# Rescheduling of a raw-Bass gated attention and ternary-FFN block: load order, deeper attention pipeline, split weight sums, work moved between engines, early down-projections

A Trainium2 kernel in raw Bass, reviewed for correctness before it was run.

## The reference

~~~python
import numpy as np
import jax
import jax.numpy as jnp
def _softmax(x, axis=-1):
    return jax.nn.softmax(x, axis=axis)
def _gelu(x):
    return jax.nn.gelu(x, approximate=True)
def _silu(x):
    return jax.nn.silu(x)
def _sigmoid(x):
    return jax.nn.sigmoid(x)
def _layernorm(x, axis=-1, eps=1e-05):
    m = jnp.mean(x, axis=axis, keepdims=True)
    v = jnp.var(x, axis=axis, keepdims=True)
    return (x - m) / jnp.sqrt(v + eps)
def _scatter_add(tgt, idx, src, axis=0):
    return tgt.at[idx].add(src)
def _segment_sum(src, seg, n):
    return jax.ops.segment_sum(src, seg, n)
kernel_name = 'mk_flamingo_gated_d1_seqx_r8_b203c1'
def setup_inputs(seed: int=0):
    np.random.seed(seed)
    _w = jnp.asarray
    def _rec_inputs():
        import jax
        import jax.numpy as jnp
        _rk = jax.random.key(seed)
        x = -0.0005207 + 1.001 * jax.random.normal(jax.random.fold_in(_rk, 1), (8, 128, 256), jnp.float32)
        _lenS = 128 - jax.random.randint(jax.random.fold_in(_rk, 7), (8,), 0, max(1, 128 // 4) + 1, jnp.int32)
        _lenS2 = 128 - jax.random.randint(jax.random.fold_in(_rk, 8), (8,), 0, max(1, 128 // 4) + 1, jnp.int32)
        _ctx_2048P = jax.random.normal(jax.random.fold_in(_rk, 11), (8, 16, 256), jnp.float32)
        _ctx_2048c = jax.random.dirichlet(jax.random.fold_in(_rk, 511), 0.3 * jnp.ones((16,), jnp.float32), (8, 128))
        _ctx_2048t = jnp.einsum('bsk,bkd->bsd', _ctx_2048c, _ctx_2048P)
        _ctx_2048t = _ctx_2048t * jax.lax.rsqrt(jnp.mean(jnp.square(_ctx_2048t)) + 1e-12) * 0.953939
        ctx_2048 = -0.000514642 + 1.00011 * (_ctx_2048t + 0.3 * jax.random.normal(jax.random.fold_in(_rk, 611), (8, 128, 256), jnp.float32))
        _g = jax.random.normal(jax.random.fold_in(_rk, 9001), (2, 1), jnp.float32)
        _g = jnp.sign(_g) * jnp.maximum(jnp.abs(_g), 1.0) + (_g == 0) * 1.0
        g_xattn = _g[0]
        g_ffn = _g[1]
        return (x, ctx_2048, g_xattn, g_ffn)
    x, ctx_2048, g_xattn, g_ffn = _rec_inputs()
    def _L0_xattn_setup():
        import jax, jax.numpy as jnp
        import numpy as np
        from math import sqrt
        key = jax.random.key(seed)
        kq, kk, kv = jax.random.split(key, 3)
        B, D, N = (8, 128, 256)
        Q = jax.random.normal(kq, (B, D, N), dtype=jnp.float32)
        K = jax.random.normal(kk, (B, D, N), dtype=jnp.float32)
        V = jax.random.normal(kv, (B, D, N), dtype=jnp.float32)
        return {'Q': Q, 'K': K, 'V': V}
    _L0_xattn_all = _L0_xattn_setup()
    _L0_xattn_in = {k: v for k, v in _L0_xattn_all.items() if k in ()}
    del _L0_xattn_all
    def _L0_ffn_setup():
        import jax, jax.numpy as jnp
        import numpy as np
        EPS = 1e-08
        def _bit_quant(w):
            scale = jnp.maximum(jnp.mean(jnp.abs(w)), EPS)
            w_ternary = jnp.clip(jnp.round(w / scale), -1.0, 1.0)
            return w + jax.lax.stop_gradient(w_ternary - w)
        key = jax.random.key(seed)
        k = jax.random.split(key, 5)
        emb, dff = (256, 1024)
        B, S = (4, 256)
        x = jax.random.normal(k[0], (B, S, emb), dtype=jnp.float32)
        w1 = jax.random.normal(k[1], (dff, emb), dtype=jnp.float32) * 0.02
        b1 = jax.random.normal(k[2], (dff,), dtype=jnp.float32) * 0.02
        w2 = jax.random.normal(k[3], (emb, dff), dtype=jnp.float32) * 0.02
        b2 = jax.random.normal(k[4], (emb,), dtype=jnp.float32) * 0.02
        return {'x': x, 'w1': w1, 'b1': b1, 'w2': w2, 'b2': b2}
    _L0_ffn_all = _L0_ffn_setup()
    _L0_ffn_in = {k: v for k, v in _L0_ffn_all.items() if k in ('w1', 'b1', 'w2', 'b2')}
    del _L0_ffn_all
    return {'x': x, 'ctx_2048': ctx_2048, 'g_xattn': g_xattn, 'g_ffn': g_ffn, 'L0_ffn_w1': _L0_ffn_in['w1'], 'L0_ffn_b1': _L0_ffn_in['b1'], 'L0_ffn_w2': _L0_ffn_in['w2'], 'L0_ffn_b2': _L0_ffn_in['b2']}
def reference(x, ctx_2048, g_xattn, g_ffn, L0_ffn_w1, L0_ffn_b1, L0_ffn_w2, L0_ffn_b2):
    import jax
    import jax.numpy as jnp
    def _L0_xattn_ref(Q, K, V):
        import jax, jax.numpy as jnp
        import numpy as np
        from math import sqrt
        dk = Q.shape[1]
        x = jnp.einsum('bdn,bdm->bnm', Q, K) / sqrt(dk)
        score = jax.nn.sigmoid(x)
        out = jnp.einsum('bvn,bnm->bvm', V, score)
        return out
    def _L0_ffn_ref(x, w1, b1, w2, b2):
        import jax, jax.numpy as jnp
        import numpy as np
        EPS = 1e-08
        def _bit_quant(w):
            scale = jnp.maximum(jnp.mean(jnp.abs(w)), EPS)
            w_ternary = jnp.clip(jnp.round(w / scale), -1.0, 1.0)
            return w + jax.lax.stop_gradient(w_ternary - w)
        w1q = _bit_quant(w1)
        w2q = _bit_quant(w2)
        h = jnp.einsum('bsd,fd->bsf', x, w1q) + b1
        h = jax.nn.gelu(h, approximate=False)
        return jnp.einsum('bsf,df->bsd', h, w2q) + b2
    x = x + jnp.tanh(g_xattn[0]) * _L0_xattn_ref(_layernorm(x, axis=-1), ctx_2048, ctx_2048)
    x = x + jnp.tanh(g_ffn[0]) * _L0_ffn_ref(_layernorm(x, axis=-1), L0_ffn_w1, L0_ffn_b1, L0_ffn_w2, L0_ffn_b2)
    return x
_drawn_inputs = setup_inputs
def setup_inputs(seed=0):
    import zlib
    import numpy as np
    out = dict(_drawn_inputs(seed))
    spreads = {}
    factors = {'L0_ffn_b1': 38.022, 'L0_ffn_b2': 64.0}
    for name, (base, spread) in spreads.items():
        noise = np.random.default_rng([zlib.crc32(name.encode()), seed]).standard_normal(out[name].shape)
        drawn = base * np.exp(spread * noise) if base else spread * noise
        out[name] = jnp.asarray(drawn.astype(out[name].dtype))
    for name, factor in factors.items():
        out[name] = (out[name] * factor).astype(out[name].dtype)
    return out
~~~

## The kernel before

This version passed the check below.

~~~python
from contextlib import ExitStack
import concourse.bass as bass
from concourse import mybir
F32 = mybir.dt.float32
F32R = mybir.dt.float32r
BF16 = mybir.dt.bfloat16
ALU = mybir.AluOpType
ACT = mybir.ActivationFunctionType
P = 128
def flamingo_gated_block(
    nc: bass.Bass,
    x: bass.AP,
    ctx_kv: bass.AP,
    g_xattn: bass.AP,
    g_ffn: bass.AP,
    w1: bass.AP,
    b1: bass.AP,
    w2: bass.AP,
    b2: bass.AP,
    out: bass.AP,
):
    B, D, N = x.shape
    F = w1.shape[0]
    NC = N // P
    FC = F // P
    TOKENS = B * D
    PAIRS = B // 2
    GROUP = 512
    NG = TOKENS // GROUP
    BPG = GROUP // D
    HALF_W = FC // 2
    SM_SCALE = float(D) ** -0.5
    LN_EPS = 1e-5
    QUANT_EPS = 1e-8
    HALF_MEAN = 0.5 / (F * N)
    assert D == P and N == 2 * P and F % (2 * P) == 0 and TOKENS % GROUP == 0
    with ExitStack() as stack:
        def sb(name, shape, dt=F32):
            return stack.enter_context(nc.sbuf_tensor(name, shape, dt))
        def sem(name):
            return stack.enter_context(nc.semaphore(name))
        x_sb = sb("x_sb", [P, B, N])
        c_sb = sb("c_sb", [P, B, N])
        w1_sb = sb("w1_sb", [P, FC, N])
        w2_sb = sb("w2_sb", [P, NC, F])
        b1_sb = sb("b1_sb", [P, FC])
        b2_sb = sb("b2_sb", [P, N])
        gates = sb("gates", [P, 2])
        ident = sb("ident", [P, P])
        ident16 = sb("ident16", [P, P], BF16)
        ones = sb("ones", [P, P])
        neg_half = sb("neg_half", [P, B])
        stats1 = sb("stats1", [P, B, 6])
        mv1 = sb("mv1", [P, B, 2])
        var1 = sb("var1", [P, B])
        rstd1 = sb("rstd1", [P, B])
        q_sb = sb("q_sb", [P, B, N])
        ctxT = sb("ctxT", [P, B, NC, P])
        PR = 3
        probs = sb("probs", [P, PR, NC, N])
        tg = sb("tg", [P, 2])
        x1 = sb("x1", [P, B, N])
        stats2 = sb("stats2", [P, B, 6])
        mv2 = sb("mv2", [P, B, 2])
        var2 = sb("var2", [P, B])
        rstd2 = sb("rstd2", [P, B])
        z_sb = sb("z_sb", [P, B, N])
        zT_hi = sb("zT_hi", [P, NC, TOKENS], F32R)
        zT_lo = sb("zT_lo", [P, NC, TOKENS], F32R)
        w_abs = sb("w_abs", [P, F * N // P], BF16)
        row_abs = sb("row_abs", [P, 2])
        thr = sb("thr", [P, 2])
        neg_thr = sb("neg_thr", [P, 2])
        below = sb("below", [P, F * N // P], BF16)
        t1 = sb("t1", [P, FC, N], BF16)
        t2 = sb("t2", [P, NC, F], BF16)
        w1T = sb("w1T", [P, NC, FC, P], F32R)
        w2T = sb("w2T", [P, FC, N], F32R)
        GR = 3
        act = sb("act", [P, GR, GROUP])
        act_hi = sb("act_hi", [P, NG, FC, GROUP], F32R)
        act_lo = sb("act_lo", [P, NG, FC, GROUP], F32R)
        b2g = sb("b2g", [P, N])
        x1b = sb("x1b", [P, B, N])
        out_sb = q_sb
        banks = [stack.enter_context(nc.psum_tensor(f"bank{i}", [P, 512], F32)) for i in range(8)]
        score_ps = [banks[0], banks[1]]
        pv_ps = [banks[2], banks[3]]
        tr_ps = [banks[4], banks[5]]
        z_ps = [banks[6], banks[7], banks[6], banks[4]]
        mean_ps = banks[7]
        wt_ps = [banks[4], banks[5], banks[5], banks[4]]
        h_ps = [banks[0], banks[1], banks[6], banks[7]]
        NH = len(h_ps)
        o_ps = [banks[2], banks[3]]
        x_loads = [(0, 1), (1, 2), (2, 4), (4, 8)]
        load_of = [next(i for i, (a, b) in enumerate(x_loads) if a <= n < b) for n in range(B)]
        x_in = [sem(f"x_in{i}") for i in range(len(x_loads))]
        c_in = [sem(f"c_in{i}") for i in range(len(x_loads))]
        w1_in, w2_in = sem("w1_in"), sem("w2_in")
        g1_in, g2_in, b1_in, b2_in = sem("g1_in"), sem("g2_in"), sem("b1_in"), sem("b2_in")
        ident_zero, ident_one, ident_ready, const_ready = (
            sem("ident_zero"), sem("ident_one"), sem("ident_ready"), sem("const_ready"))
        stats1_done, mv1_done, var1_done, rstd1_done, q_done = (
            sem("stats1_done"), sem("mv1_done"), sem("var1_done"), sem("rstd1_done"), sem("q_done"))
        ctx_tr, ctxT_done = sem("ctx_tr"), sem("ctxT_done")
        scores_done, probs_done, pv_done = sem("scores_done"), sem("probs_done"), sem("pv_done")
        tg_done, x1_done = sem("tg_done"), sem("x1_done")
        stats2_done, mv2_done, var2_done, rstd2_done, z_done = (
            sem("stats2_done"), sem("mv2_done"), sem("var2_done"), sem("rstd2_done"), sem("z_done"))
        z_tr, zhi_done, zlo_done = sem("z_tr"), sem("zhi_done"), sem("zlo_done")
        abs_done, mean_done, thr_done = sem("abs_done"), sem("mean_done"), sem("thr_done")
        below_done, tern_done = sem("below_done"), sem("tern_done")
        w_tr, wT_done = sem("w_tr"), sem("wT_done")
        h_done, act_done, hi_done, lo_done = sem("h_done"), sem("act_done"), sem("hi_done"), sem("lo_done")
        b2g_done, x1b_done, o_done, out_done, stored = (
            sem("b2g_done"), sem("x1b_done"), sem("o_done"), sem("out_done"), sem("stored"))
        x_dram = x.rearrange("b d n -> d b n")
        c_dram = ctx_kv.rearrange("b d n -> d b n")
        out_dram = out.rearrange("b d n -> d b n")
        w1_dram = w1.rearrange("(p j) n -> p j n", j=FC)
        b1_dram = b1.rearrange("(p j) -> p j", j=FC)
        w2_dram = w2.rearrange("(c p) f -> p c f", p=P)
        block = stack.enter_context(nc.Block())
        @block.sync
        def _(sp):
            for i, (a, b) in enumerate(x_loads):
                sp.dma_start(x_sb[:, a:b, :], x_dram[:, a:b, :]).then_inc(x_in[i], 16)
                sp.dma_start(c_sb[:, a:b, :], c_dram[:, a:b, :]).then_inc(c_in[i], 16)
            sp.dma_start(w1_sb[:, :, :], w1_dram).then_inc(w1_in, 16)
            sp.dma_start(w2_sb[:, :, :], w2_dram).then_inc(w2_in, 16)
            for b in range(B):
                sp.wait_ge(out_done, b + 1)
                sp.dma_start(out_dram[:, b, :], out_sb[:, b, :]).then_inc(stored, 16)
            sp.wait_ge(stored, 16 * B)
        @block.gpsimd
        def _(pool):
            pool.dma_start(gates[:, 0:1], g_xattn.partition_broadcast(P)).then_inc(g1_in, 16)
            nc.gpsimd.memset(ident[:, :], 0.0).then_inc(ident_zero, 1)
            nc.gpsimd.memset(neg_half[:, :], -0.5).then_inc(const_ready, 1)
            pool.wait_ge(ident_zero, 1)
            nc.gpsimd.affine_select(out=ident[:, :], in_=ident[:, :], compare_op=ALU.not_equal, fill=1.0,
                                    base=0, pattern=[[-1, P]], channel_multiplier=1).then_inc(ident_one, 1)
            def rstd(mv, var, r, mv_sem, var_sem, r_sem, a, b):
                pool.wait_ge(mv_sem, b)
                nc.gpsimd.tensor_scalar(var[:, a:b], mv[:, a:b, 1], LN_EPS, None, ALU.add).then_inc(var_sem, b - a)
                pool.wait_ge(var_sem, b)
                pool.wait_ge(const_ready, 1)
                nc.gpsimd.tensor_tensor(r[:, a:b], var[:, a:b], neg_half[:, a:b], ALU.pow).then_inc(r_sem, b - a)
            rstd(mv1, var1, rstd1, mv1_done, var1_done, rstd1_done, 0, 1)
            pool.dma_start(gates[:, 1:2], g_ffn.partition_broadcast(P)).then_inc(g2_in, 16)
            pool.dma_start(b1_sb[:, :], b1_dram).then_inc(b1_in, 16)
            pool.dma_start(b2_sb[:, :], b2.partition_broadcast(P)).then_inc(b2_in, 16)
            rstd(mv1, var1, rstd1, mv1_done, var1_done, rstd1_done, 1, 2)
            rstd(mv1, var1, rstd1, mv1_done, var1_done, rstd1_done, 2, 4)
            for b in range(B):
                rstd(mv2, var2, rstd2, mv2_done, var2_done, rstd2_done, b, b + 1)
                if b in (0, 2):
                    rstd(mv1, var1, rstd1, mv1_done, var1_done, rstd1_done, b + 4, b + 6)
            pool.wait_ge(b2_in, 16)
            pool.wait_ge(tg_done, 1)
            nc.gpsimd.tensor_scalar(b2g[:, :], b2_sb[:, :], tg[:, 1:2], 1.0, ALU.mult, ALU.mult).then_inc(b2g_done, 1)
            pool.wait_ge(b2g_done, 1)
            for b in range(B):
                pool.wait_ge(x1_done, b + 1)
                nc.gpsimd.tensor_tensor(x1b[:, b, :], x1[:, b, :], b2g[:, :], ALU.add).then_inc(x1b_done, 1)
        @block.scalar
        def _(act_e):
            nc.scalar.preload_act_table(ACT.Sigmoid)
            def ctxT_copy(b):
                act_e.wait_ge(ctx_tr, b + 1)
                nc.scalar.activation(ctxT[:, b, :, :], tr_ps[b % 2][:, 0:N].rearrange("p (c v) -> p c v", c=NC),
                                     ACT.Copy).then_inc(ctxT_done, 1)
            def sigmoid(b):
                act_e.wait_ge(scores_done, b + 1)
                if b >= PR:
                    act_e.wait_ge(pv_done, b - PR + 1)
                nc.scalar.activation(probs[:, b % PR, :, :], score_ps[b % 2][:, :].rearrange("p (c m) -> p c m", c=NC),
                                     ACT.Sigmoid, scale=SM_SCALE).then_inc(probs_done, 1)
            def z_hi(k):
                act_e.wait_ge(z_tr, k + 1)
                nc.scalar.activation(
                    zT_hi[:, :, 2 * k * P:(2 * k + 2) * P].rearrange("p c (b t) -> p b c t", b=2),
                    z_ps[k][:, :].rearrange("p (b c t) -> p b c t", b=2, c=NC), ACT.Copy).then_inc(zhi_done, 1)
            def abs_sum(w, i, w_sem):
                act_e.wait_ge(w_sem, 16)
                if i:
                    act_e.wait_ge(abs_done, i)
                nc.scalar.activation(w_abs[:, :], w, ACT.Abs, accum_out=row_abs[:, i:i + 1]).then_inc(abs_done, 1)
            def wT_copy(dst, i):
                act_e.wait_ge(w_tr, i + 1)
                nc.scalar.activation(dst, wt_ps[i][:, :].bitcast(BF16), ACT.Copy).then_inc(wT_done, 1)
            def gelu(u):
                g, j = divmod(u, FC)
                act_e.wait_ge(h_done, u + 1)
                if u == 0:
                    act_e.wait_ge(b1_in, 16)
                if u >= GR:
                    act_e.wait_ge(lo_done, u - GR + 1)
                nc.scalar.activation(act[:, u % GR, :], h_ps[u % NH][:, :], ACT.Gelu,
                                     bias=b1_sb[:, j:j + 1]).then_inc(act_done, 1)
                nc.scalar.activation(act_hi[:, g, j, :], h_ps[u % NH][:, :], ACT.Gelu,
                                     bias=b1_sb[:, j:j + 1]).then_inc(hi_done, 1)
            ctxT_copy(0)
            sigmoid(0)
            act_e.wait_ge(g1_in, 16)
            act_e.wait_ge(g2_in, 16)
            nc.scalar.activation(tg[:, :], gates[:, :], ACT.Tanh).then_inc(tg_done, 1)
            for b in range(1, B):
                ctxT_copy(b)
                sigmoid(b)
                if b == 4:
                    abs_sum(w1_sb[:, :, :].rearrange("p j n -> p (j n)"), 0, w1_in)
                if b == 3:
                    z_hi(0)
                if b == 5:
                    z_hi(1)
                if b == 6:
                    abs_sum(w2_sb[:, :, :].rearrange("p c f -> p (c f)"), 1, w2_in)
                if b == 7:
                    for c in range(NC):
                        wT_copy(w1T[:, c, :, :].rearrange("p j f -> p (j f)"), c)
            z_hi(2)
            z_hi(3)
            for u in range(NG * FC):
                gelu(u)
                if u == FC - 1:
                    for h in range(2):
                        wT_copy(w2T[:, h * HALF_W:(h + 1) * HALF_W, :].rearrange("p j d -> p (j d)"), 2 + h)
        @block.vector
        def _(dve):
            nc.vector.memset(ones[:, :], 1.0).then_inc(const_ready, 1)
            dve.wait_ge(ident_one, 1)
            nc.vector.tensor_copy(ident16[:, :], ident[:, :]).then_inc(ident_ready, 1)
            def ln_stats(src, stats, mv, s_sem, mv_sem, b):
                nc.vector.bn_stats(stats[:, b, :], src[:, b, :]).then_inc(s_sem, 1)
                dve.wait_ge(s_sem, b + 1)
                nc.vector.bn_aggr(mv[:, b, :], stats[:, b, :]).then_inc(mv_sem, 1)
            def stats_x(b):
                dve.wait_ge(x_in[load_of[b]], 16)
                ln_stats(x_sb, stats1, mv1, stats1_done, mv1_done, b)
            def normed(dst, src, mv, r, r_sem, d_sem, b):
                dve.wait_ge(r_sem, b + 1)
                nc.vector.tensor_scalar(dst[:, b, :], src[:, b, :], mv[:, b, 0:1], r[:, b:b + 1],
                                        ALU.subtract, ALU.mult).then_inc(d_sem, 1)
            def q_of(b):
                normed(q_sb, x_sb, mv1, rstd1, rstd1_done, q_done, b)
            def residual1(b):
                dve.wait_ge(pv_done, b + 1)
                dve.wait_ge(tg_done, 1)
                nc.vector.scalar_tensor_tensor(out=x1[:, b, :], in0=pv_ps[b % 2][:, 0:N], scalar=tg[:, 0:1],
                                               in1=x_sb[:, b, :], op0=ALU.mult, op1=ALU.add).then_inc(x1_done, 1)
                dve.wait_ge(x1_done, b + 1)
                ln_stats(x1, stats2, mv2, stats2_done, mv2_done, b)
            def z_of(b):
                normed(z_sb, x1, mv2, rstd2, rstd2_done, z_done, b)
            def z_lo(k):
                dve.wait_ge(zhi_done, k + 1)
                tokens = slice(2 * k * P, (2 * k + 2) * P)
                nc.vector.tensor_tensor(
                    zT_lo[:, :, tokens].rearrange("p c (b t) -> p b c t", b=2),
                    z_ps[k][:, :].rearrange("p (b c t) -> p b c t", b=2, c=NC),
                    zT_hi[:, :, tokens].bitcast(F32).rearrange("p c (b t) -> p b c t", b=2),
                    ALU.subtract).then_inc(zlo_done, 1)
            def threshold(i):
                dve.wait_ge(mean_done, i + 1)
                nc.vector.tensor_scalar(thr[:, i:i + 1], mean_ps[:, 0:1], HALF_MEAN, 0.5 * QUANT_EPS,
                                        ALU.mult, ALU.max).then_inc(thr_done, 1)
                nc.vector.tensor_scalar(neg_thr[:, i:i + 1], mean_ps[:, 0:1], -HALF_MEAN, -0.5 * QUANT_EPS,
                                        ALU.mult, ALU.min).then_inc(thr_done, 1)
            def ternary(w, t, i, h, n):
                step = F * N // P // n
                part = slice(h * step, (h + 1) * step)
                dve.wait_ge(thr_done, 2 * i + 2)
                nc.vector.tensor_scalar(below[:, part], w[:, part], neg_thr[:, i:i + 1], None,
                                        ALU.is_lt).then_inc(below_done, 1)
                dve.wait_ge(below_done, i * n + h + 1)
                nc.vector.scalar_tensor_tensor(out=t[:, part], in0=w[:, part], scalar=thr[:, i:i + 1],
                                               in1=below[:, part], op0=ALU.is_gt,
                                               op1=ALU.subtract).then_inc(tern_done, 1)
            def ternary1(h):
                ternary(w1_sb[:, :, :].rearrange("p j n -> p (j n)"), t1[:, :, :].rearrange("p j n -> p (j n)"), 0, h, 2)
            def ternary2(h):
                if h == 0:
                    dve.wait_ge(tern_done, 2)
                ternary(w2_sb[:, :, :].rearrange("p c f -> p (c f)"), t2[:, :, :].rearrange("p c f -> p (c f)"), 1, h, 2)
            def act_rest(u):
                g, j = divmod(u, FC)
                dve.wait_ge(act_done, u + 1)
                dve.wait_ge(hi_done, u + 1)
                nc.vector.tensor_tensor(act_lo[:, g, j, :], act[:, u % GR, :], act_hi[:, g, j, :].bitcast(F32),
                                        ALU.subtract).then_inc(lo_done, 1)
            def residual2(b):
                dve.wait_ge(o_done, b + 1)
                dve.wait_ge(x1b_done, b + 1)
                nc.vector.scalar_tensor_tensor(out=out_sb[:, b, :], in0=o_ps[b % 2][:, 0:N], scalar=tg[:, 1:2],
                                               in1=x1b[:, b, :], op0=ALU.mult, op1=ALU.add).then_inc(out_done, 1)
            stats_x(0)
            stats_x(1)
            q_of(0)
            stats_x(2)
            q_of(1)
            stats_x(3)
            for b in range(B):
                if b + 4 < B:
                    stats_x(b + 4)
                if b + 2 < B:
                    q_of(b + 2)
                residual1(b)
                if b >= 1:
                    z_of(b - 1)
                if b == 3:
                    z_lo(0)
                if b == 5:
                    threshold(0)
                    z_lo(1)
                    ternary1(0)
                if b == 6:
                    ternary1(1)
                if b == 7:
                    threshold(1)
            z_of(B - 1)
            z_lo(2)
            z_lo(3)
            ternary2(0)
            ternary2(1)
            for u in range(NG * FC):
                act_rest(u)
                if u >= 2 * FC - 2:
                    pass
            for b in range(B):
                residual2(b)
        @block.tensor
        def _(pe):
            def ctx_transposes(b):
                pe.wait_ge(c_in[load_of[b]], 16)
                if b >= 2:
                    pe.wait_ge(ctxT_done, b - 1)
                for c in range(NC):
                    mm = nc.tensor.transpose(tr_ps[b % 2][:, c * P:(c + 1) * P], c_sb[:, b, c * P:(c + 1) * P],
                                             ident[:, :])
                mm.then_inc(ctx_tr, 1)
            def scores(b):
                pe.wait_ge(q_done, b + 1)
                if b >= 2:
                    pe.wait_ge(probs_done, b - 1)
                for c in range(NC):
                    mm = nc.tensor.matmul(score_ps[b % 2][:, c * N:(c + 1) * N], q_sb[:, b, c * P:(c + 1) * P],
                                          c_sb[:, b, :], start=True, stop=True)
                mm.then_inc(scores_done, 1)
            def pv(b):
                pe.wait_ge(ctxT_done, b + 1)
                pe.wait_ge(probs_done, b + 1)
                if b >= 2:
                    pe.wait_ge(x1_done, b - 1)
                for c in range(NC):
                    mm = nc.tensor.matmul(pv_ps[b % 2][:, 0:N], ctxT[:, b, c, :], probs[:, b % PR, c, :],
                                          start=(c == 0), stop=(c == NC - 1))
                mm.then_inc(pv_done, 1)
            def z_transposes(k):
                pe.wait_ge(z_done, 2 * k + 2)
                if k == 1:
                    pe.wait_ge(thr_done, 2)
                if k == 2:
                    pe.wait_ge(zlo_done, 1)
                if k == 3:
                    pe.wait_ge(wT_done, 1)
                for b in range(2):
                    for c in range(NC):
                        mm = nc.tensor.transpose(z_ps[k][:, (2 * b + c) * P:(2 * b + c + 1) * P],
                                                 z_sb[:, 2 * k + b, c * P:(c + 1) * P], ident[:, :])
                mm.then_inc(z_tr, 1)
            def mean(i):
                pe.wait_ge(abs_done, i + 1)
                pe.wait_ge(const_ready, 2)
                if i == 1:
                    pe.wait_ge(zlo_done, 2)
                nc.tensor.matmul(mean_ps[:, 0:1], ones[:, :], row_abs[:, i:i + 1], start=True,
                                 stop=True).then_inc(mean_done, 1)
            def w1_transposes():
                pe.wait_ge(tern_done, 2)
                pe.wait_ge(ctxT_done, B)
                for c in range(NC):
                    for j in range(FC):
                        mm = nc.tensor.transpose(wt_ps[c][:, :].bitcast(BF16)[:, j * P:(j + 1) * P],
                                                 t1[:, j, c * P:(c + 1) * P], ident16[:, :])
                    mm.then_inc(w_tr, 1)
            def w2_transposes(h):
                pe.wait_ge(tern_done, 4)
                pe.wait_ge(wT_done, 2)
                if h == 1:
                    pe.wait_ge(zlo_done, 4)
                by_slot = t2[:, :, :].rearrange("p c (f j) -> p c j f", j=FC)
                for j in range(HALF_W):
                    for c in range(NC):
                        mm = nc.tensor.transpose(
                            wt_ps[2 + h][:, :].bitcast(BF16)[:, (j * NC + c) * P:(j * NC + c + 1) * P],
                            by_slot[:, c, h * HALF_W + j, :], ident16[:, :])
                mm.then_inc(w_tr, 1)
            def up(u):
                g, j = divmod(u, FC)
                if j == 0:
                    pe.wait_ge(zlo_done, (g + 1) * BPG // 2)
                if u == 0:
                    pe.wait_ge(wT_done, 2)
                if u >= NH:
                    pe.wait_ge(hi_done, u - NH + 1)
                elif u < 2:
                    pe.wait_ge(probs_done, B)
                elif u == 2:
                    pe.wait_ge(zlo_done, 3)
                else:
                    pe.wait_ge(thr_done, 4)
                tokens = slice(g * GROUP, (g + 1) * GROUP)
                for c in range(NC):
                    for k, part in enumerate((zT_hi, zT_lo)):
                        mm = nc.tensor.matmul(h_ps[u % NH][:, :], w1T[:, c, j, :], part[:, c, tokens],
                                              start=(c == 0 and k == 0), stop=(c == NC - 1 and k == 1))
                mm.then_inc(h_done, 1)
            def down(b):
                g, t = divmod(b, BPG)
                pe.wait_ge(lo_done, (g + 1) * FC)
                if b == 0:
                    pe.wait_ge(wT_done, 4)
                    pe.wait_ge(x1_done, B)
                if b >= 2:
                    pe.wait_ge(out_done, b - 1)
                tokens = slice(t * D, (t + 1) * D)
                for j in range(FC):
                    for k, part in enumerate((act_hi, act_lo)):
                        mm = nc.tensor.matmul(o_ps[b % 2][:, 0:N], part[:, g, j, tokens], w2T[:, j, :],
                                              start=(j == 0 and k == 0), stop=(j == FC - 1 and k == 1))
                mm.then_inc(o_done, 1)
            pe.wait_ge(ident_one, 1)
            ctx_transposes(0)
            scores(0)
            ctx_transposes(1)
            scores(1)
            for b in range(B):
                if b + 2 < B:
                    ctx_transposes(b + 2)
                pv(b)
                if b + 2 < B:
                    scores(b + 2)
                if b == 3:
                    z_transposes(0)
                if b == 5:
                    mean(0)
                    z_transposes(1)
                if b == 6:
                    mean(1)
            pe.wait_ge(ident_ready, 1)
            w1_transposes()
            z_transposes(2)
            for u in range(FC):
                up(u)
                if u == 1:
                    z_transposes(3)
            for h in range(2):
                w2_transposes(h)
            for u in range(FC, 2 * FC):
                up(u)
            for b in range(B):
                down(b)
_INS = ["x", "ctx_2048", "g_xattn", "g_ffn", "L0_ffn_w1", "L0_ffn_b1", "L0_ffn_w2", "L0_ffn_b2"]
def kernel(**inputs):
    import numpy as np
    import concourse.bacc as bacc
    from concourse.bass_utils import run_bass_kernel_spmd
    nc = bacc.Bacc("TRN2", target_bir_lowering=False, num_devices=1)
    arrays, args = {}, []
    for name in _INS:
        a = np.ascontiguousarray(inputs[name])
        arrays[f"in_{name}"] = a
        args.append(nc.dram_tensor(f"in_{name}", a.shape, mybir.dt.from_np(a.dtype), kind="ExternalInput").ap())
    shape = inputs["x"].shape
    args.append(nc.dram_tensor("out_x", shape, F32, kind="ExternalOutput").ap())
    flamingo_gated_block(nc, *args)
    r = run_bass_kernel_spmd(nc, [arrays], core_ids=[0])
    return r.results[0]["out_x"]
~~~

## The change

The change evens out engine load in a hand-synchronised kernel. Attention and the layernorms become a skewed step loop on ScalarE, VectorE and TensorE, the weight-magnitude sums are halved, and the small bias loads move to the sync queue. The below-threshold mask of `w2` is computed on GpSimd in eight parts, and the high half of the even first-group GELU tiles is rounded on VectorE instead of by a second GELU. The first two down-projections and residuals are interleaved with the second group's up-projections.

~~~diff
--- before.py
+++ after.py
@@ -67,9 +67,9 @@
         z_sb = sb("z_sb", [P, B, N])
         zT_hi = sb("zT_hi", [P, NC, TOKENS], F32R)
         zT_lo = sb("zT_lo", [P, NC, TOKENS], F32R)
         w_abs = sb("w_abs", [P, F * N // P], BF16)
-        row_abs = sb("row_abs", [P, 2])
+        row_abs = sb("row_abs", [P, 2, 2])
         thr = sb("thr", [P, 2])
         neg_thr = sb("neg_thr", [P, 2])
         below = sb("below", [P, F * N // P], BF16)
         t1 = sb("t1", [P, FC, N], BF16)
@@ -109,9 +109,10 @@
         stats2_done, mv2_done, var2_done, rstd2_done, z_done = (
             sem("stats2_done"), sem("mv2_done"), sem("var2_done"), sem("rstd2_done"), sem("z_done"))
         z_tr, zhi_done, zlo_done = sem("z_tr"), sem("zhi_done"), sem("zlo_done")
         abs_done, mean_done, thr_done = sem("abs_done"), sem("mean_done"), sem("thr_done")
-        below_done, tern_done = sem("below_done"), sem("tern_done")
+        below_done, below2_done, tern_done = sem("below_done"), sem("below2_done"), sem("tern_done")
+        h_free, hi2_done = sem("h_free"), sem("hi2_done")
         w_tr, wT_done = sem("w_tr"), sem("wT_done")
         h_done, act_done, hi_done, lo_done = sem("h_done"), sem("act_done"), sem("hi_done"), sem("lo_done")
         b2g_done, x1b_done, o_done, out_done, stored = (
             sem("b2g_done"), sem("x1b_done"), sem("o_done"), sem("out_done"), sem("stored"))
@@ -120,44 +121,65 @@
         out_dram = out.rearrange("b d n -> d b n")
         w1_dram = w1.rearrange("(p j) n -> p j n", j=FC)
         b1_dram = b1.rearrange("(p j) -> p j", j=FC)
         w2_dram = w2.rearrange("(c p) f -> p c f", p=P)
+        WCOLS = F * N // P
+        BELOW_PART = WCOLS // 8
+        w1_flat = w1_sb[:, :, :].rearrange("p j n -> p (j n)")
+        w2_flat = w2_sb[:, :, :].rearrange("p c f -> p (c f)")
+        t1_flat = t1[:, :, :].rearrange("p j n -> p (j n)")
+        t2_flat = t2[:, :, :].rearrange("p c f -> p (c f)")
+        HI_ON_VECTOR = [u for u in range(FC) if u % 2 == 0]
+        hi_count = [sum(v not in HI_ON_VECTOR for v in range(u + 1)) for u in range(NG * FC)]
         block = stack.enter_context(nc.Block())
         @block.sync
         def _(sp):
-            for i, (a, b) in enumerate(x_loads):
+            def load_batches(i):
+                a, b = x_loads[i]
                 sp.dma_start(x_sb[:, a:b, :], x_dram[:, a:b, :]).then_inc(x_in[i], 16)
                 sp.dma_start(c_sb[:, a:b, :], c_dram[:, a:b, :]).then_inc(c_in[i], 16)
+            load_batches(0)
+            load_batches(1)
+            load_batches(2)
             sp.dma_start(w1_sb[:, :, :], w1_dram).then_inc(w1_in, 16)
+            load_batches(3)
             sp.dma_start(w2_sb[:, :, :], w2_dram).then_inc(w2_in, 16)
+            sp.dma_start(b1_sb[:, :], b1_dram).then_inc(b1_in, 16)
+            sp.dma_start(b2_sb[:, :], b2.partition_broadcast(P)).then_inc(b2_in, 16)
             for b in range(B):
                 sp.wait_ge(out_done, b + 1)
                 sp.dma_start(out_dram[:, b, :], out_sb[:, b, :]).then_inc(stored, 16)
             sp.wait_ge(stored, 16 * B)
         @block.gpsimd
         def _(pool):
-            pool.dma_start(gates[:, 0:1], g_xattn.partition_broadcast(P)).then_inc(g1_in, 16)
             nc.gpsimd.memset(ident[:, :], 0.0).then_inc(ident_zero, 1)
             nc.gpsimd.memset(neg_half[:, :], -0.5).then_inc(const_ready, 1)
             pool.wait_ge(ident_zero, 1)
             nc.gpsimd.affine_select(out=ident[:, :], in_=ident[:, :], compare_op=ALU.not_equal, fill=1.0,
                                     base=0, pattern=[[-1, P]], channel_multiplier=1).then_inc(ident_one, 1)
+            pool.dma_start(gates[:, 0:1], g_xattn.partition_broadcast(P)).then_inc(g1_in, 16)
+            pool.dma_start(gates[:, 1:2], g_ffn.partition_broadcast(P)).then_inc(g2_in, 16)
             def rstd(mv, var, r, mv_sem, var_sem, r_sem, a, b):
                 pool.wait_ge(mv_sem, b)
                 nc.gpsimd.tensor_scalar(var[:, a:b], mv[:, a:b, 1], LN_EPS, None, ALU.add).then_inc(var_sem, b - a)
                 pool.wait_ge(var_sem, b)
                 pool.wait_ge(const_ready, 1)
                 nc.gpsimd.tensor_tensor(r[:, a:b], var[:, a:b], neg_half[:, a:b], ALU.pow).then_inc(r_sem, b - a)
-            rstd(mv1, var1, rstd1, mv1_done, var1_done, rstd1_done, 0, 1)
-            pool.dma_start(gates[:, 1:2], g_ffn.partition_broadcast(P)).then_inc(g2_in, 16)
-            pool.dma_start(b1_sb[:, :], b1_dram).then_inc(b1_in, 16)
-            pool.dma_start(b2_sb[:, :], b2.partition_broadcast(P)).then_inc(b2_in, 16)
-            rstd(mv1, var1, rstd1, mv1_done, var1_done, rstd1_done, 1, 2)
-            rstd(mv1, var1, rstd1, mv1_done, var1_done, rstd1_done, 2, 4)
+            def below2(h):
+                pool.wait_ge(thr_done, 4)
+                if h == 0:
+                    pool.wait_ge(tern_done, 2)
+                part = slice(h * BELOW_PART, (h + 1) * BELOW_PART)
+                nc.gpsimd.tensor_scalar(below[:, part], w2_flat[:, part], neg_thr[:, 1:2], None,
+                                        ALU.is_lt).then_inc(below2_done, 1)
+            for a, b in ((0, 1), (1, 2), (2, 4), (4, 6), (6, 8)):
+                rstd(mv1, var1, rstd1, mv1_done, var1_done, rstd1_done, a, b)
             for b in range(B):
                 rstd(mv2, var2, rstd2, mv2_done, var2_done, rstd2_done, b, b + 1)
-                if b in (0, 2):
-                    rstd(mv1, var1, rstd1, mv1_done, var1_done, rstd1_done, b + 4, b + 6)
+                if b >= B - 2:
+                    below2(b - B + 2)
+            for h in range(2, WCOLS // BELOW_PART):
+                below2(h)
             pool.wait_ge(b2_in, 16)
             pool.wait_ge(tg_done, 1)
             nc.gpsimd.tensor_scalar(b2g[:, :], b2_sb[:, :], tg[:, 1:2], 1.0, ALU.mult, ALU.mult).then_inc(b2g_done, 1)
             pool.wait_ge(b2g_done, 1)
@@ -181,13 +203,15 @@
                 act_e.wait_ge(z_tr, k + 1)
                 nc.scalar.activation(
                     zT_hi[:, :, 2 * k * P:(2 * k + 2) * P].rearrange("p c (b t) -> p b c t", b=2),
                     z_ps[k][:, :].rearrange("p (b c t) -> p b c t", b=2, c=NC), ACT.Copy).then_inc(zhi_done, 1)
-            def abs_sum(w, i, w_sem):
+            def abs_sum(w, i, h, w_sem):
                 act_e.wait_ge(w_sem, 16)
-                if i:
-                    act_e.wait_ge(abs_done, i)
-                nc.scalar.activation(w_abs[:, :], w, ACT.Abs, accum_out=row_abs[:, i:i + 1]).then_inc(abs_done, 1)
+                if 2 * i + h:
+                    act_e.wait_ge(abs_done, 2 * i + h)
+                part = slice(h * WCOLS // 2, (h + 1) * WCOLS // 2)
+                nc.scalar.activation(w_abs[:, part], w[:, part], ACT.Abs,
+                                     accum_out=row_abs[:, i, h:h + 1]).then_inc(abs_done, 1)
             def wT_copy(dst, i):
                 act_e.wait_ge(w_tr, i + 1)
                 nc.scalar.activation(dst, wt_ps[i][:, :].bitcast(BF16), ACT.Copy).then_inc(wT_done, 1)
             def gelu(u):
@@ -196,35 +220,34 @@
                 if u == 0:
                     act_e.wait_ge(b1_in, 16)
                 if u >= GR:
                     act_e.wait_ge(lo_done, u - GR + 1)
-                nc.scalar.activation(act[:, u % GR, :], h_ps[u % NH][:, :], ACT.Gelu,
-                                     bias=b1_sb[:, j:j + 1]).then_inc(act_done, 1)
-                nc.scalar.activation(act_hi[:, g, j, :], h_ps[u % NH][:, :], ACT.Gelu,
-                                     bias=b1_sb[:, j:j + 1]).then_inc(hi_done, 1)
-            ctxT_copy(0)
-            sigmoid(0)
-            act_e.wait_ge(g1_in, 16)
-            act_e.wait_ge(g2_in, 16)
-            nc.scalar.activation(tg[:, :], gates[:, :], ACT.Tanh).then_inc(tg_done, 1)
-            for b in range(1, B):
-                ctxT_copy(b)
-                sigmoid(b)
-                if b == 4:
-                    abs_sum(w1_sb[:, :, :].rearrange("p j n -> p (j n)"), 0, w1_in)
-                if b == 3:
-                    z_hi(0)
-                if b == 5:
-                    z_hi(1)
-                if b == 6:
-                    abs_sum(w2_sb[:, :, :].rearrange("p c f -> p (c f)"), 1, w2_in)
-                if b == 7:
+                first = nc.scalar.activation(act[:, u % GR, :], h_ps[u % NH][:, :], ACT.Gelu, bias=b1_sb[:, j:j + 1])
+                first.then_inc(act_done, 1)
+                if u not in HI_ON_VECTOR:
+                    nc.scalar.activation(act_hi[:, g, j, :], h_ps[u % NH][:, :], ACT.Gelu,
+                                         bias=b1_sb[:, j:j + 1]).then_inc(hi_done, 1)
+            for s in range(B + 4):
+                if s < B:
+                    ctxT_copy(s)
+                    sigmoid(s)
+                if s == 0:
+                    act_e.wait_ge(g1_in, 16)
+                    act_e.wait_ge(g2_in, 16)
+                    nc.scalar.activation(tg[:, :], gates[:, :], ACT.Tanh).then_inc(tg_done, 1)
+                if s in (3, 4):
+                    abs_sum(w1_flat, 0, s - 3, w1_in)
+                if s in (6, 7):
+                    abs_sum(w2_flat, 1, s - 6, w2_in)
+                if s in (5, 7, 9):
+                    z_hi((s - 5) // 2)
+                if s == 8:
                     for c in range(NC):
                         wT_copy(w1T[:, c, :, :].rearrange("p j f -> p (j f)"), c)
-            z_hi(2)
-            z_hi(3)
             for u in range(NG * FC):
                 gelu(u)
+                if u == 1:
+                    z_hi(3)
                 if u == FC - 1:
                     for h in range(2):
                         wT_copy(w2T[:, h * HALF_W:(h + 1) * HALF_W, :].rearrange("p j d -> p (j d)"), 2 + h)
         @block.vector
@@ -267,28 +290,32 @@
                 nc.vector.tensor_scalar(thr[:, i:i + 1], mean_ps[:, 0:1], HALF_MEAN, 0.5 * QUANT_EPS,
                                         ALU.mult, ALU.max).then_inc(thr_done, 1)
                 nc.vector.tensor_scalar(neg_thr[:, i:i + 1], mean_ps[:, 0:1], -HALF_MEAN, -0.5 * QUANT_EPS,
                                         ALU.mult, ALU.min).then_inc(thr_done, 1)
-            def ternary(w, t, i, h, n):
-                step = F * N // P // n
-                part = slice(h * step, (h + 1) * step)
-                dve.wait_ge(thr_done, 2 * i + 2)
-                nc.vector.tensor_scalar(below[:, part], w[:, part], neg_thr[:, i:i + 1], None,
+            def ternary1(h):
+                part = slice(h * WCOLS // 2, (h + 1) * WCOLS // 2)
+                dve.wait_ge(thr_done, 2)
+                nc.vector.tensor_scalar(below[:, part], w1_flat[:, part], neg_thr[:, 0:1], None,
                                         ALU.is_lt).then_inc(below_done, 1)
-                dve.wait_ge(below_done, i * n + h + 1)
-                nc.vector.scalar_tensor_tensor(out=t[:, part], in0=w[:, part], scalar=thr[:, i:i + 1],
+                dve.wait_ge(below_done, h + 1)
+                nc.vector.scalar_tensor_tensor(out=t1_flat[:, part], in0=w1_flat[:, part], scalar=thr[:, 0:1],
                                                in1=below[:, part], op0=ALU.is_gt,
                                                op1=ALU.subtract).then_inc(tern_done, 1)
-            def ternary1(h):
-                ternary(w1_sb[:, :, :].rearrange("p j n -> p (j n)"), t1[:, :, :].rearrange("p j n -> p (j n)"), 0, h, 2)
             def ternary2(h):
-                if h == 0:
-                    dve.wait_ge(tern_done, 2)
-                ternary(w2_sb[:, :, :].rearrange("p c f -> p (c f)"), t2[:, :, :].rearrange("p c f -> p (c f)"), 1, h, 2)
+                part = slice(h * WCOLS // 2, (h + 1) * WCOLS // 2)
+                dve.wait_ge(thr_done, 4)
+                dve.wait_ge(below2_done, (h + 1) * WCOLS // 2 // BELOW_PART)
+                nc.vector.scalar_tensor_tensor(out=t2_flat[:, part], in0=w2_flat[:, part], scalar=thr[:, 1:2],
+                                               in1=below[:, part], op0=ALU.is_gt,
+                                               op1=ALU.subtract).then_inc(tern_done, 1)
             def act_rest(u):
                 g, j = divmod(u, FC)
                 dve.wait_ge(act_done, u + 1)
-                dve.wait_ge(hi_done, u + 1)
+                if u in HI_ON_VECTOR:
+                    nc.vector.tensor_copy(act_hi[:, g, j, :], act[:, u % GR, :]).then_inc(hi2_done, 1)
+                    dve.wait_ge(hi2_done, HI_ON_VECTOR.index(u) + 1)
+                else:
+                    dve.wait_ge(hi_done, hi_count[u])
                 nc.vector.tensor_tensor(act_lo[:, g, j, :], act[:, u % GR, :], act_hi[:, g, j, :].bitcast(F32),
                                         ALU.subtract).then_inc(lo_done, 1)
             def residual2(b):
                 dve.wait_ge(o_done, b + 1)
@@ -298,38 +325,42 @@
             stats_x(0)
             stats_x(1)
             q_of(0)
             stats_x(2)
+            stats_x(3)
             q_of(1)
-            stats_x(3)
-            for b in range(B):
-                if b + 4 < B:
-                    stats_x(b + 4)
-                if b + 2 < B:
-                    q_of(b + 2)
-                residual1(b)
-                if b >= 1:
-                    z_of(b - 1)
-                if b == 3:
+            for s in range(B + 4):
+                if s + 2 < B:
+                    q_of(s + 2)
+                if s < B - 4:
+                    stats_x(s + 4)
+                if 2 <= s < B + 2:
+                    residual1(s - 2)
+                if 3 <= s < B + 3:
+                    z_of(s - 3)
+                if s == 5:
+                    threshold(0)
+                    ternary1(0)
                     z_lo(0)
-                if b == 5:
-                    threshold(0)
+                if s == 6:
+                    ternary1(1)
+                if s == 7:
                     z_lo(1)
-                    ternary1(0)
-                if b == 6:
-                    ternary1(1)
-                if b == 7:
+                if s == 8:
                     threshold(1)
-            z_of(B - 1)
-            z_lo(2)
-            z_lo(3)
-            ternary2(0)
-            ternary2(1)
+                if s == 9:
+                    z_lo(2)
             for u in range(NG * FC):
                 act_rest(u)
-                if u >= 2 * FC - 2:
-                    pass
-            for b in range(B):
+                if u == 1:
+                    z_lo(3)
+                if u in (2, 4):
+                    ternary2((u - 2) // 2)
+                if u == FC + 3:
+                    residual2(0)
+                if u == FC + 5:
+                    residual2(1)
+            for b in range(2, B):
                 residual2(b)
         @block.tensor
         def _(pe):
             def ctx_transposes(b):
@@ -370,14 +401,16 @@
                         mm = nc.tensor.transpose(z_ps[k][:, (2 * b + c) * P:(2 * b + c + 1) * P],
                                                  z_sb[:, 2 * k + b, c * P:(c + 1) * P], ident[:, :])
                 mm.then_inc(z_tr, 1)
             def mean(i):
-                pe.wait_ge(abs_done, i + 1)
+                pe.wait_ge(abs_done, 2 * i + 2)
                 pe.wait_ge(const_ready, 2)
                 if i == 1:
                     pe.wait_ge(zlo_done, 2)
-                nc.tensor.matmul(mean_ps[:, 0:1], ones[:, :], row_abs[:, i:i + 1], start=True,
-                                 stop=True).then_inc(mean_done, 1)
+                for h in range(2):
+                    mm = nc.tensor.matmul(mean_ps[:, 0:1], ones[:, :], row_abs[:, i, h:h + 1], start=(h == 0),
+                                          stop=(h == 1))
+                mm.then_inc(mean_done, 1)
             def w1_transposes():
                 pe.wait_ge(tern_done, 2)
                 pe.wait_ge(ctxT_done, B)
                 for c in range(NC):
@@ -403,9 +436,11 @@
                     pe.wait_ge(zlo_done, (g + 1) * BPG // 2)
                 if u == 0:
                     pe.wait_ge(wT_done, 2)
                 if u >= NH:
-                    pe.wait_ge(hi_done, u - NH + 1)
+                    pe.wait_ge(act_done, u - NH + 1)
+                    if u - NH not in HI_ON_VECTOR:
+                        pe.wait_ge(hi_done, hi_count[u - NH])
                 elif u < 2:
                     pe.wait_ge(probs_done, B)
                 elif u == 2:
                     pe.wait_ge(zlo_done, 3)
@@ -431,37 +466,39 @@
                         mm = nc.tensor.matmul(o_ps[b % 2][:, 0:N], part[:, g, j, tokens], w2T[:, j, :],
                                               start=(j == 0 and k == 0), stop=(j == FC - 1 and k == 1))
                 mm.then_inc(o_done, 1)
             pe.wait_ge(ident_one, 1)
-            ctx_transposes(0)
-            scores(0)
-            ctx_transposes(1)
-            scores(1)
-            for b in range(B):
-                if b + 2 < B:
-                    ctx_transposes(b + 2)
-                pv(b)
-                if b + 2 < B:
-                    scores(b + 2)
-                if b == 3:
-                    z_transposes(0)
-                if b == 5:
+            for s in range(B + 2):
+                if s < B:
+                    ctx_transposes(s)
+                    scores(s)
+                if s >= 2:
+                    pv(s - 2)
+                if s == 5:
                     mean(0)
-                    z_transposes(1)
-                if b == 6:
+                if s == 7:
+                    pass
+                if s == 8:
                     mean(1)
-            pe.wait_ge(ident_ready, 1)
-            w1_transposes()
-            z_transposes(2)
+                    pe.wait_ge(ident_ready, 1)
+                    w1_transposes()
+                if s in (5, 7, 9):
+                    z_transposes((s - 5) // 2)
             for u in range(FC):
                 up(u)
                 if u == 1:
                     z_transposes(3)
             for h in range(2):
                 w2_transposes(h)
-            for u in range(FC, 2 * FC):
+            up(FC)
+            up(FC + 1)
+            down(0)
+            up(FC + 2)
+            up(FC + 3)
+            down(1)
+            for u in range(FC + 4, 2 * FC):
                 up(u)
-            for b in range(B):
+            for b in range(2, B):
                 down(b)
 _INS = ["x", "ctx_2048", "g_xattn", "g_ffn", "L0_ffn_w1", "L0_ffn_b1", "L0_ffn_w2", "L0_ffn_b2"]
 def kernel(**inputs):
     import numpy as np
~~~

## The check

The check is the build for the chip, then a run in the instruction-level simulator with its race detector on. The run must end, and the outputs must be finite and agree with the reference within bounds. The ways it can end:

A. it passes
B. a data race: two accesses to the same memory (SBUF, PSUM or DRAM) that nothing orders, a PSUM bank conflict among them
C. a semaphore race: a wait that different increments can meet, or an increment or clear that is not ordered with a wait and can change what the wait sees
D. deadlock or hang: instructions wait on each other for ever, whether the build finds the cycle, the simulator stops, or the run times out
E. NaN or inf turns up in an output or on the way
F. wrong values: finite, but they differ from the reference by more than the check allows
G. a read of memory that was never written or still holds another tile's data, or an access out of bounds
H. the build refuses the kernel: no space, an operand or instruction that the hardware rules do not allow, or a check of the builder such as low-precision accumulation
I. the chip stops the program with an error

## The review, before the run

Sizes: B=8, NC=2, FC=8, NG=2, WCOLS=2048, BELOW_PART=256, GR=3, NH=4.

**Queue order (deadlock).** This carries the most risk, because every engine's program was reordered.
- GpSimd now runs all of `rstd1` before any `rstd2`. `rstd1(6,8)` needs `stats_x(7)`, which VectorE issues at s=3 ahead of `z_of(0)`, the first consumer of `rstd2`. `q_of(2)` at s=0 needs `mv1_done` 4, and `stats_x(3)` now precedes it.
- `below2(0)` sits between `rstd2(6)` and `rstd2(7)` and waits `thr_done` 4. `threshold(1)` is at VectorE s=8 and needs `mean(1)` at TensorE s=8. That needs `abs_done` 4 (ScalarE s=7) and `zlo_done` 2 (VectorE s=7). None of these needs `rstd2(7)`, which is first used by `z_of(7)` at s=10.
- `mean(0)` at s=5 needs `abs_done` 2 from ScalarE s=3 and s=4. `z_transposes(0)`, `(1)` and `(2)` need `z_done` 2, 4 and 6, reached at VectorE s=4, 6 and 8.
- TensorE issues `z_transposes(3)` after `up(1)`, ScalarE `z_hi(3)` after `gelu(1)`, and VectorE `z_lo(3)` after `act_rest(1)`. The orders agree.
- `ternary2(1)` at u=4 precedes the `w2_transposes` that follow `up(7)`. `down(0)` needs `lo_done` 8 and `wT_done` 4, both available from `gelu(7)` and the copies after it. `residual2(0)` at u=11 follows `down(0)`, issued before `up(10)`; `residual2(1)` at u=13 follows `down(1)`, issued before `up(12)`.

**PSUM reuse.**
- Bank 7: `mean(0)`, then `z_transposes(1)` after `thr_done` 2, `mean(1)` after `zlo_done` 2, `up(3)` after `thr_done` 4.
- Bank 6: z pair 0, pair 2 after `zlo_done` 1, `up(2)` after `zlo_done` 3.
- Banks 4 and 5: `ctxT_done` 8 guards `w1_transposes`; `wT_done` 1 guards z pair 3; `wT_done` 2 and `zlo_done` 4 guard the w2 halves.
- Banks 2 and 3: `x1_done` 8 guards `down(0)` and the later `down(1)`; `out_done` b-1 guards the rest.
- h banks: `up(u)` waits `act_done` u-3 and, where ScalarE reads twice, `hi_done, hi_count[u - NH]`. `hi_count` is 0,1,1,2,2,3,3,4, then 5 to 12, matching ScalarE's increments for u=1,3,5,7,8 to 15. An even tile below 8 has only one ScalarE reader.

**`below`.** `ternary1` reads it on VectorE and GpSimd then overwrites it. `pool.wait_ge(tern_done, 2)` covers both halves, and GpSimd order covers the later parts. `ternary2` waits `below2_done` 4 and then 8, exactly the parts up to the end of the half it reads. The `w2` load is ordered transitively through `abs_done`, `mean_done` and `thr_done`.

**`act`, `act_hi`, `act_lo`.** The VectorE copy is followed by `dve.wait_ge(hi2_done, HI_ON_VECTOR.index(u) + 1)`, so its same-engine read-after-write is fenced. `lo_done` follows both reads of `act`, so the three-slot ring guarded by `u - GR + 1` holds. TensorE reaches `act_hi` through `lo_done`, which follows either producer.

**`row_abs`, `w_abs`.** Each of four columns is written once. `mean` waits `2 * i + 2` and accumulates the two halves with start on h=0 and stop on h=1. `mm.then_inc` fires on the last matmul.

**Semaphores.** Every new semaphore has one incrementing engine, and `h_free` is never used. `const_ready` still has two, GpSimd and VectorE, with GpSimd waiting for 1; that is unchanged from the passing version.

**Loads.** Every `b1_sb` and `b2_sb` reader still waits on its own semaphore. The sync queue does no cast or accumulate here, so the hardware descriptor path suffices, as the Trainium skill's "DMA: Bandwidth & Descriptors" describes.

**Shapes, space, numerics.** The flat views and slices have matching widths of 1024 or 256. SBUF stays near 200 KiB per partition, and `row_abs` grows by eight bytes. Halving the mean changes only rounding. The VectorE write to F32R follows the precedent of `zT_lo`; even an unrounded high part would be paired with a consistent low part.

**Least trusted.** `below2` on GpSimd: an `is_lt` with a pointer scalar and BF16 output, a combination the earlier code used only on VectorE. The earlier code already uses GpSimd `tensor_scalar` with a pointer scalar, and no PSUM operand is involved.

Chances: A 86%, B 4%, C 2%, D 2%, E 0.5%, F 2%, G 0.5%, H 2.5%, I 0.5%.

Forecast: A

## The result

The version passed the check.

## Which parts matter

Each of these was run through the same check:

- the change without its part at lines 302 to 379 (from `q_of(1)`) of the kernel before: was refused by the build ("AssertionError: matmul output free dimension mismatch: expected 2 (rhs free dimension), but got 1 /   line 509, in kernel: flamingo_gated_block(nc, *args) /   line 360, in flamingo_gated_block: @block.tensor")

## Why

The pass shows that the build accepted the kernel, the run ended, the race detector stayed silent and the values agreed. Which line carries which part of that is read from the code, except for the one run with a part left out.

**Split weight sum.** `row_abs` became `[P, 2, 2]`, and ScalarE writes four separate columns with `accum_out=row_abs[:, i, h:h + 1]`. TensorE waits `pe.wait_ge(abs_done, 2 * i + 2)`, then adds two columns with `start=(h == 0)` and `stop=(h == 1)`. Leaving out the part from `q_of(1)` restores the old operand `row_abs[:, i:i + 1]`, which is now two columns wide against an output one column wide. The build refused it: "expected 2 (rhs free dimension), but got 1". Keeping the old wait of `i + 1` would let `mean(0)` read the second column before its sum is done (not run).

**Fewer `hi_done` increments.** In the first group ScalarE writes `act_hi` only for u = 1, 3, 5, 7, so `hi_count` runs 0, 1, 1, 2, 2, 3, 3, 4, and then 5 to 12. Both VectorE and TensorE use it.

Suppose `act_rest` had kept `u + 1` in its `else` branch, for the tiles that ScalarE rounds (not run). On VectorE, `act_rest(3)` would wait for `hi_done` 4, which only `gelu(7)` gives. On ScalarE, `gelu(6)` comes before `gelu(7)` and waits `lo_done` 4, which only `act_rest(3)` gives. That is a deadlock.

**High part on VectorE.** `dve.wait_ge(hi2_done, HI_ON_VECTOR.index(u) + 1)` separates the copy into `act_hi` from the subtraction that reads it. `lo_done` follows both reads of `act`, so the wait `u - GR + 1` still protects the three slots. An even tile of the first group has a single ScalarE reader of its PSUM bank, so TensorE needs only `act_done` before reusing that bank.

**Shared `below` buffer.** VectorE uses it for `w1`, then GpSimd overwrites it for `w2`. `pool.wait_ge(tern_done, 2)` holds GpSimd until both `ternary1` halves have read it. `ternary2` waits `below2_done` 4 and then 8, the number of 256-column parts up to the end of the half it reads. Without the wait on `tern_done`, GpSimd would still have `thr_done` 4, which VectorE gives after both `ternary1` halves in its own program order; whether the check accepts that order was not run.

**GpSimd order.** `below2(0)` stands between `rstd2(6)` and `rstd2(7)` and waits for `threshold(1)`, at VectorE s=8. The first use of `rstd2(7)` is `z_of(7)` at s=10, so no cycle forms. Had `below2(0)` followed b=4 instead, `rstd2(5)` would stand behind it. `z_of(5)` precedes `threshold(1)` within s=8 and would wait for ever (not run).

**Early down-projections.** `down(0)` waits `lo_done` 8 and `wT_done` 4. Both come from work placed before it, and `residual2(0)` follows `act_rest(11)`. Moved ahead of `act_rest(7)`, `residual2(0)` would wait for a `down(0)` that itself waits for `act_rest(7)` (not run).

The left-out part also held the new VectorE loop, but its refusal came in the tensor block. It says nothing about that loop's order. No run shows any of the waits above to be necessary, nor that the new schedule is faster.

## On a chip

A simulator pass leaves speed open, and with it the aim of balancing the engines. The Trainium skill's SBUF page says that VectorE and GpSimd share a port pair as an exclusive lock, so the GpSimd `below2` parts can block, or be blocked by, VectorE instructions that use it. Nothing shown settles whether the chip rounds the VectorE copy into the F32R `act_hi` as the simulator does.

## The review in hindsight

The forecast was right. The deciding step was walking each engine's new order with step numbers: it placed `below2(0)` against `threshold(1)` at s=8 and `z_of(7)` at s=10. The written-out `hi_count` list, compared with ScalarE's real increments, closed another place where a hang could hide. The `row_abs` paragraph covered the coupling that the one extra run later showed, although it checked the count and the flags and did not spell out the operand width.

One sentence was weaker than it sounded: "even an unrounded high part would be paired with a consistent low part". If the copy left `act_hi` equal to `act`, the subtraction would give zero. The compensation would then be gone, and accuracy would rest on how the matmul treats the operand, which nothing shown describes. The `zT_lo` precedent shows VectorE writing F32R, but for a low part, not a high one. The pass, not that argument, closed the question, and for the simulator only.

Naming the GpSimd `is_lt` with BF16 output as least trusted was fair, since the earlier code ran that combination only on VectorE.

## What to carry to other kernels

When a change reshapes a small shared buffer, follow every reader's index. Here one reader left on the old index of `row_abs` was enough for the build to refuse the kernel. When work moves off an engine, recount the increments that engine still makes and compare them, trip by trip, with every wait on that semaphore. When one engine writes a tile and reads it in its next instruction, look for a semaphore wait between the two: the Trainium skill's VectorE page reports stale reads on trn2 without one.
